# A change to a kernel

A Trainium2 kernel in Tile. Each change is traced through the code before it is run; then its result is given, and at the end why.

## The inputs

From the reference program:

~~~python
kernel_name = 'mk_conv_attn_hybrid_d4_conv_nchw256_a631f3'
~~~

The reference program's inputs, by name, type and shape:

~~~text
x: float32 [2, 256, 32, 32]
L0_conv_Wq: float32 [256, 256]
L0_conv_bq: float32 [256]
L0_conv_Wk: float32 [256, 256]
L0_conv_bk: float32 [256]
L0_conv_Wv: float32 [256, 256]
L0_conv_bv: float32 [256]
L0_conv_Wo: float32 [256, 256]
L0_conv_bo: float32 [256]
L1_conv_gn_w: float32 [256]
L1_conv_gn_b: float32 [256]
L1_conv_w_in: float32 [1536, 256]
L1_conv_w_out: float32 [256, 512]
L1_conv_b_out: float32 [256]
L2_attn_w_qkv: float32 [768, 256]
L2_attn_b_qkv: float32 [768]
L2_attn_rel_pos: float32 [8, 127]
L2_attn_w_out: float32 [256, 256]
L2_attn_b_out: float32 [256]
L2_ffn_Wr: float32 [256, 8]
L2_ffn_br: float32 [8]
L2_ffn_ln_g: float32 [8, 256]
L2_ffn_ln_b: float32 [8, 256]
L2_ffn_W1: float32 [8, 256, 1024]
L2_ffn_b1: float32 [8, 1024]
L2_ffn_W2: float32 [8, 1024, 256]
L2_ffn_b2: float32 [8, 256]
L3_attn_Wt: float32 [256, 32]
L3_attn_Wx: float32 [256, 32]
L3_attn_bh: float32 [32]
L3_attn_Wa: float32 [32, 1]
L3_attn_ba: float32 [1]
L3_ffn_gate_w: float32 [256, 8]
L3_ffn_gate_b: float32 [8]
L3_ffn_W1: float32 [8, 256, 512]
L3_ffn_b1: float32 [8, 512]
L3_ffn_W2: float32 [8, 512, 256]
L3_ffn_b2: float32 [8, 256]
~~~

## The kernel

This version passes the check below. Parts that the changes do not touch are left out, as marked.

~~~python
from contextlib import ExitStack
import numpy as np
import concourse.bacc as bacc
import concourse.bass as bass
import concourse.tile as tile
from concourse import mybir
from concourse._compat import with_exitstack
from concourse.ap import dram_disjoint_views
from concourse.bass_utils import run_bass_kernel_spmd
from concourse.masks import make_identity
F32 = mybir.dt.float32
BF16 = mybir.dt.bfloat16
# ... lines 13 to 16 left out
AX = mybir.AxisListType
PSUM = bass.MemoryType.PSUM
P = 128
B, C, N = 2, 256, 1024
T = B * N
NT = T // P
CC = C // P
CH = 512
NCH = T // CH
CHUNKS = NCH * (2 + 4)
WIN = 64
SHIFT = WIN // 2
E = 8
# ... lines 30 to 35 left out
def drain(steps):
    while True:
        try:
            next(steps)
        except StopIteration as end:
            return end.value
class Steps:
    def __init__(self, steps):
        self.steps, self.done, self.value = steps, False, None
    def step(self):
        try:
            next(self.steps)
        except StopIteration as end:
            if not self.done:
                self.done, self.value = True, end.value
    def drain(self):
        while not self.done:
            self.step()
def broadcast(ap, shape):
    return ap.unsqueeze(len(shape) - 1).to_broadcast(shape)
class Stack:
# ... lines 57 to 124 left out
    def attention(self, chunks, pools):
        nc = self.nc
        p_t, p_o, p_r, sb = pools
# ... lines 128 to 131 left out
        def score(n):
# ... lines 133 to 135 left out
            for half in range(2):
                part = slice(64 * half, 64 * half + 64)
# ... lines 138 to 140 left out
            nc.scalar.activation(e, ps, AF.Exp)
# ... lines 142 to 144 left out
            elif j == 1:
# ... lines 146 to 150 left out
        def accumulate(n):
# ... lines 152 to 154 left out
            e = weights.pop(n)
            for r, v in enumerate(c["v"](j)):
                for half in range(2):
                    part = slice(64 * half, 64 * half + 64)
                    nc.tensor.matmul(
                        c["po"][64 * r : 64 * r + 64, half, :], lhsT=v[part, :], rhs=e[part, r, :],
# ... lines 161 to 167 left out
        def divide(c):
# ... lines 169 to 176 left out
            nc.scalar.activation(total, ps, AF.Copy, accum_out=self.added[:, number : number + 1])
# ... lines 178 to 181 left out
            for half in (slice(0, CH // 2), slice(CH // 2, CH)):
                nc.vector.reciprocal(den[:, half], total[:, half])
                nc.vector.tensor_tensor(to[:, half], o[:, 0, half], den[:, half], ALU.mult)
            nc.gpsimd.tensor_tensor(inverses, inverses, den, ALU.add)
        todo = {}
        later = lambda at, *fs: todo.setdefault(at, []).extend(fs)
        at = 0
        for i, c in enumerate(chunks):
# ... lines 190 to 192 left out
            later(at + 2, lambda c=c: divide(c))
            later(at + 4, c["finish"])
            for k, extras in c.get("extras", {}).items():
                later(c["at"] + k, *extras)
            if i + 1 < len(chunks):
                later(at - 4, chunks[i + 1]["prepare"])
        chunks[0]["prepare"]()
        scored = 0
        for n in range(at + 5):
            ahead = 2 if 0 < n < at and steps[n][1] == 0 else 1
            while scored < min(n + ahead + 1, at):
                score(scored)
                scored += 1
            if n < at:
                accumulate(n)
            for f in todo.pop(n, []):
                f()
        nc.vector.tensor_reduce(self.extremes[:, 1:2], inverses, AX.X, ALU.max)
    def attention_pools(self, ctx):
        pool = lambda name, bufs: ctx.enter_context(self.tc.tile_pool(name=name, bufs=bufs, space=PSUM))
        sb = ctx.enter_context(self.tc.tile_pool(name="att_sb", bufs=2, side="right"))
        return pool("p_t", 2), pool("p_o", 1), pool("p_r", 2), sb
    def verdict(self):
# ... lines 216 to 218 left out
        with self.tc.tile_pool(name="vd_ps", bufs=1, space=PSUM) as psum:
# ... lines 220 to 223 left out
            nc.vector.tensor_reduce(most, ps, AX.X, ALU.max)
        ok = tl("ok", [1, n + 1])
        for r, limit in enumerate((2.0**60, 2.0**40, 2.0**40, -(2.0**-60))):
# ... lines 227 to 229 left out
        nc.vector.tensor_reduce(good, ok, AX.X, ALU.min)
# ... lines 231 to 239 left out
    def front(self, xT, weights, tokens, done):
# ... lines 241 to 243 left out
        with ExitStack() as ctx:
            first = ExitStack()
            pool = lambda on, name, **kw: on.enter_context(tc.tile_pool(name=name, **{"bufs": 1, **kw}))
# ... lines 247 to 253 left out
            v0 = big.tile([P, NT, 4, 64], F32, name="v")
# ... lines 255 to 274 left out
            def chunk0(t, o):
                def finish():
                    if o == CC - 1:
                        output0(t)
                    if (t, o) == (NCH - 1, CC - 1):
                        first.close()
                        tokens()
                        pools1.append(pool(ctx, "l1_late", side="right"))
                cols = slice(t * CH, (t + 1) * CH)
                return {
                    "prepare": lambda: None,
                    "n": 4 * NT,
                    "q": lambda: q0[:, o, cols],
                    "k": lambda j: [
                        k0[64 * r : 64 * r + 64, j // NT, (j % NT) * P : (j % NT + 1) * P] for r in range(2)
                    ],
                    "v": lambda j: [v0[:, j % NT, j // NT, :]] * 2,
                    "o": lambda: q0[:, o, cols],
                    "finish": finish,
                }
            w1 = pool(ctx, "l1_w", side="right")
            pools1 = [pool(ctx, "l1_early", side="right")]
            two = pool(ctx, "l1_two", bufs=2, side="right")
# ... lines 298 to 321 left out
            def values(b, i):
                ps = bank()
                for c in range(CC):
                    nc.tensor.matmul(
                        ps, lhsT=xn[b][:, c, i * P : (i + 1) * P], rhs=w_in[:, c, 2 * HID :],
                        start=(c == 0), stop=(c == CC - 1),
                    )
                nc.scalar.copy(v[b][:, i, :], ps)
# ... lines 330 to 353 left out
            def chunk1(b, pair, t):
# ... lines 355 to 357 left out
                def finish():
                    if pair == PAIRS - 1 and t == N // CH - 1:
                        output1(b)
                        done(b, bank)
# ... lines 362 to 366 left out
                return {
# ... lines 368 to 375 left out
                    "finish": finish,
# ... lines 377 to 379 left out
            for b, at, first_step, apart in ((0, NCH, 8, 4), (1, NCH * CC + 5, N // P - 2, 1)):
                ready = [lambda b=b: norm(b), *(lambda b=b, i=i: values(b, i) for i in range(N // P))]
                ready += [lambda: None, lambda b=b: heads(b, 0)]
                for i, f in enumerate(ready):
                    step = first_step + apart * i
                    for c in chunks[at:]:
                        if step < c["n"]:
                            c.setdefault("extras", {}).setdefault(step, []).append(f)
# ... lines 388 to 390 left out
    def project0(self, pool, psum, xT, weights, to):
# ... lines 392 to 414 left out
        for t in range(NCH):
# ... lines 416 to 427 left out
            for o in range(CC):
                ps = project(wk, o, t)
                for r in range(2):
                    mine, other = (slice(64 * a, 64 * a + 64) for a in (r, 1 - r))
                    to = k[mine, 2 * o + r, cols]
                    if r:
                        nc.scalar.activation(to, ps[mine], AF.Identity, bias=bk[mine, o : o + 1])
# ... lines 435 to 483 left out
    def window_attention(self, t, u, uT, weights, amid):
        tc, nc = self.tc, self.nc
        H, D = 8, 32
        Q = P // D
        with ExitStack() as ctx:
            w = ctx.enter_context(tc.tile_pool(name="wa_w", bufs=1))
            sb = ctx.enter_context(tc.tile_pool(name="wa_sb", bufs=2))
            psum = lambda name, bufs: ctx.enter_context(tc.tile_pool(name=name, bufs=bufs, space=PSUM))
# ... lines 492 to 500 left out
            for i in range(NT):
# ... lines 502 to 504 left out
            bias = w.tile([P, Q, CC, WIN], F32, name="bias")
# ... lines 506 to 511 left out
            for o in range(CC):
                nc.vector.tensor_copy(bias[:, :, o, :], turned[:, o * Q : (o + 1) * Q, ::-1])
            nc.vector.tensor_copy(last, bias)
# ... lines 515 to 519 left out
            def project(g, part):
                to, first, name = ((q, 0, "qh"), (k, CC, "kh"))[part]
                to[g] = sb.tile([P, CC, CH], F32, name=name)
                for o in range(CC):
# ... lines 524 to 531 left out
                    nc.scalar.activation(to[g][:, o, :], ps, AF.Identity, bias=bias_of)
# ... lines 533 to 542 left out
            def scores(g):
# ... lines 544 to 554 left out
                for n in range(4):
                    i = 4 * g + n
                    l = sb.tile([P, Q, CC, WIN], F32, name="l", bufs=9)
                    of = last if (i + 1) % (N // P) == 0 else bias
                    nc.vector.scalar_tensor_tensor(
                        l, s[:, :, n], float(D) ** -0.5, of, ALU.mult, ALU.add
                    )
                    nc.scalar.activation(l, l, AF.Exp)
                    e[i] = l
            spare = []
            def free(k=0):
                if not spare:
                    s = p_s.tile([P, Q, 4, CC, WIN], F32, name="ps_s")
                    spare.extend(s[:, a].rearrange("p n o q -> p (n o q)") for a in range(Q))
                spare.append(spare.pop(0))
                return spare[-1]
            outs = {}
            def values(i):
                to = av[:, :, i % 2]
                l, va = e.pop(i), v.pop(i)
                for a in range(Q):
                    for r in range(2):
                        rows = slice(WIN * r, WIN * (r + 1))
                        nc.tensor.matmul(
                            to[D * a : D * (a + 1), r, 1, :], lhsT=self.ones[rows, 0:D],
                            rhs=l[rows, a], start=True, stop=True,
                        )
                for o in range(CC):
                    for a in range(Q):
                        h = o * Q + a
                        for r in range(2):
                            rows = slice(WIN * r, WIN * (r + 1))
                            nc.tensor.matmul(
                                to[D * a : D * (a + 1), r, 0, WIN * o : WIN * (o + 1)],
                                lhsT=va[rows, D * h : D * (h + 1)], rhs=l[rows, a, o, :], start=True, stop=True,
                            )
                rec = inverse[:, i]
                turn = lambda x: x.rearrange("p r (o q) -> p o r q", o=CC)
                nc.vector.reciprocal(rec, turn(to[:, :, 1, :]))
                outs[i] = sb.tile([P, CC, 2, WIN], F32, name="oT")
                nc.vector.tensor_tensor(outs[i], turn(to[:, :, 0, :]), rec, ALU.mult)
            def output(i):
                oT = outs.pop(i)
# ... lines 598 to 607 left out
            for i in range(NT):
                values(i)
# ... lines 610 to 614 left out
            output(NT - 1)
            amid(NT - 1, None, free)
    def start_extreme(self, ctx):
        pool = ctx.enter_context(self.tc.tile_pool(name="inv", bufs=1, side="right"))
        self.inverse = pool.tile([P, NT, 2, 2, WIN], F32, name="inverse")
    def extreme(self):
        nc = self.nc
        nc.vector.tensor_reduce(self.extremes[:, 0:1], self.added, AX.X, ALU.max)
        every = self.inverse.rearrange("p i o r q -> p (i o r q)")
        nc.vector.tensor_reduce(self.extremes[:, 2:3], every, AX.X, ALU.max)
        nc.vector.tensor_reduce(self.extremes[:, 3:4], every, AX.X, ALU.min, negate=True)
    def tables(self):
# ... lines 627 to 629 left out
        tmp = ctx.enter_context(self.tc.tile_pool(name="dp_tmp", bufs=1))
# ... lines 631 to 645 left out
        before = tmp.tile([P, P], F32, name="dp_before")
# ... lines 647 to 650 left out
        self.before = tl("before_bf", [P, P], BF16)
        nc.vector.tensor_copy(self.before, before)
        W = N // P * E
# ... lines 654 to 659 left out
        later = tmp.tile([W, W + E], F32, name="dp_later")
        nc.vector.tensor_scalar(later, d, 0.0, None, ALU.is_gt)
        self.earlier = tl("earlier", [W, W + E], BF16)
        nc.vector.tensor_tensor(self.earlier, same, later, ALU.mult)
# ... lines 664 to 671 left out
    def route(self, pool, bank, uT, wr, br, normalise, top):
        nc = self.nc
        J = uT.shape[2] // CH
        NT = 4 * J
        shape = [P, NT, E]
# ... lines 677 to 695 left out
        one = tl("rt_one", [P, NT])
# ... lines 697 to 702 left out
        nc.vector.tensor_reduce(one, lg, AX.X, ALU.max)
        nc.vector.tensor_tensor(lg, lg, broadcast(one, shape), ALU.subtract)
        nc.scalar.activation(lg, lg, AF.Exp)
        nc.vector.tensor_reduce(one, lg, AX.X, ALU.add)
# ... lines 707 to 710 left out
        for k, hot in enumerate((h0, h1)):
            nc.vector.tensor_reduce(top[:, k, :], left, AX.X, ALU.max)
            nc.vector.tensor_tensor(eq, left, broadcast(top[:, k, :], shape), ALU.is_equal)
            nc.vector.tensor_tensor(eq, eq, over_tokens(rank), ALU.mult)
            nc.vector.tensor_reduce(one, eq, AX.X, ALU.max)
# ... lines 716 to 720 left out
        if normalise:
            nc.vector.tensor_tensor(one, top[:, 0, :], top[:, 1, :], ALU.add)
            nc.vector.reciprocal(one, one)
            nc.vector.tensor_tensor(top, top, one.unsqueeze(1).to_broadcast([P, 2, NT]), ALU.mult)
        return h0, h1
    def dispatch(self, pool, keep, bank, hots, before=None):
        nc = self.nc
        tl = lambda name, shape, dtype=F32: pool.tile(shape, dtype, name=f"dp_{name}")
        NT = N // P
        W = NT * E
# ... lines 731 to 744 left out
        number, end, start = (tl(n, [P, kinds, E], F32) for n in ("number", "end", "start"))
# ... lines 746 to 753 left out
        if before is None:
# ... lines 755 to 757 left out
            kept = [keep.tile([P, 2, E], F32, name="dp_kept"), keep.tile([P, 2, E], F32, name="dp_kept_n")]
            nc.vector.tensor_copy(kept[0], number)
            nc.vector.tensor_copy(kept[1][:, 0], ps[:, W:])
            nc.vector.tensor_copy(kept[1][:, 1], some)
            first = 0
        else:
            kept = before[3]
            nc.vector.tensor_copy(number[:, 0:2], kept[0])
            nc.vector.tensor_tensor(n, ps[:, W:], kept[1][:, 0], ALU.add)
            blocks(some, n, BLOCK - 1)
            less(number[:, 2], some, kept[1][:, 1], 1)
            first = 1
        flat = lambda a: a.rearrange("p k e -> p (k e)")
        nc.vector.tensor_tensor_scan(flat(end), self.ones[:, 0 : kinds * E], flat(number), 0.0, ALU.mult, ALU.add)
        nc.vector.tensor_tensor(start, end, number, ALU.subtract)
# ... lines 773 to 777 left out
        else:
            less(low_at, start[:, 1], number[:, 0], BLOCK)
            nc.vector.tensor_tensor(low_at, low_at, kept[1][:, 0], ALU.add)
            less(limit, kept[1][:, 0], kept[1][:, 1], BLOCK)
# ... lines 782 to 785 left out
        past = flat(tl("at_lo1", [P, NT, P], BF16))[0:1, 0 : all_blocks * kinds * E]
        past = past.rearrange("p (b k) -> p b k", k=kinds * E)
        expert_i = keep.tile([1, all_blocks], I32, name="expert_i")
        nc.vector.tensor_tensor(
            past, flat(end)[0:1].unsqueeze(1).to_broadcast([1, all_blocks, kinds * E]),
# ... lines 791 to 793 left out
        nc.vector.tensor_reduce(expert, past, AX.X, ALU.add)
        nc.vector.tensor_copy(expert_i, expert)
        nc.vector.tensor_scalar(expert_i, expert_i, E - 1, None, ALU.bitwise_and)
        shape = [P, NT, E]
# ... lines 798 to 805 left out
        slot = tl("slot", [P, 2, NT])
        mine = tl("mine", shape)
        for k in range(2):
            nc.vector.tensor_tensor(mine, place, hots[k], ALU.mult)
            nc.vector.tensor_reduce(slot[:, k, :], mine, AX.X, ALU.add)
        slot_i, low_i = tl("slot_i", [P, 2, NT], I32), tl("low_i", [P, 2, NT], I32)
# ... lines 812 to 814 left out
        low, high = tl("low", [P, 2, NT], BF16), tl("high", [P, 2, NT], BF16)
# ... lines 816 to 818 left out
        for k in range(2):
            yield
            at_lo = tl(f"at_lo{k}", [P, NT, P], BF16)
            nc.vector.tensor_tensor(
                at_lo, self.iota_lo.unsqueeze(1).to_broadcast([P, NT, P]),
                low[:, k, :].unsqueeze(2).to_broadcast([P, NT, P]), ALU.is_equal,
            )
            wide = [P, NT, all_blocks]
            at_hi = tl("at_hi", wide, BF16)
            what = tl(f"what{k}", [P, NT, 2, all_blocks], BF16)
# ... lines 829 to 833 left out
            for i in range(NT):
                nc.tensor.matmul(
                    got, lhsT=at_lo[:, i, :], rhs=what[:, i], start=(k == 0 and i == 0), stop=(k == 1 and i == NT - 1)
                )
        yield
        table = keep.tile([P, 2, all_blocks], F32, name="dp_table")
# ... lines 840 to 846 left out
        gives, takes = (keep.tile([P, all_blocks], U32, name=n) for n in ("gives", "takes"))
# ... lines 848 to 854 left out
        return takes, gives, expert_i, kept, table
    def experts(self, pools, banks, rows, given, slots, w1, w2, hid, scaled):
# ... lines 857 to 861 left out
        wp, sb = pools
# ... lines 863 to 877 left out
        def fetch_second(b):
            second[b] = wp.tile([P, w2.shape[2]], F32, name="w2", tag="w2")
            nc.sync.dma_start(out=second[b], in_=w2[bass.ds(ids.pop(b), 1)].rearrange("o p x -> p (o x)"))
        def turn(b):
            x, a = tokens.pop(b), first[b]
            ps = banks["x"]()[:, 0:C].rearrange("p (c n) -> p c n", c=CC)
            for c in range(CC):
                nc.tensor.transpose(ps[:, c, :], x[:, c * P : (c + 1) * P], self.ident)
            xT = sb.tile([P, CC, P], F32, name="xgT")
            at = CC * hid + HB
            if scaled:
                for c in range(CC):
                    nc.vector.tensor_scalar(
                        xT[:, c, :], ps[:, c, :], a[:, at + c : at + c + 1],
                        a[:, at + CC + c : at + CC + c + 1], ALU.mult, ALU.add,
                    )
            else:
                nc.vector.tensor_copy(xT, ps)
            inputs[b] = xT
# ... lines 897 to 906 left out
        def middle(b, n):
            h = raw.pop((b, n))
# ... lines 909 to 912 left out
            for j in range(CH // P):
                at = CC * hid + n * (CH // P) + j
                cols = slice(j * P, (j + 1) * P)
                nc.scalar.activation(hidden[b, n][:, cols], ps[:, cols], AF.Gelu, bias=first[b][:, at : at + 1])
        def down(b, n):
            if n == 0:
                sums[b] = banks["y"]()[:, 0:C]
            h = hidden.pop((b, n))
# ... lines 921 to 926 left out
            if n == HH - 1:
                y = sb.tile([P, C], F32, name="y", bufs=3)
                nc.vector.tensor_tensor(y, sums.pop(b), second.pop(b)[:, HB * C : (HB + 1) * C], ALU.add)
# ... lines 930 to 938 left out
        for k in range(-3, len(parts)):
            if k + 3 < len(parts) and parts[k + 3][1] == 0:
                turn(parts[k + 3][0])
# ... lines 942 to 964 left out
    UNITS = 32
    ROWS = P // UNITS
    GROUPS, FOURS = P // UNITS, UNITS // ROWS
    def additive_weights(self, w):
        nc = self.nc
        U, R, M = self.UNITS, self.ROWS, self.FOURS
        aa = {}
        for n in ("wt", "wx"):
            aa[n] = w.tile([P, CC, R, U], F32, name=f"sb_{n}")
            for r in range(R):
                nc.sync.dma_start(
                    out=aa[n][:, :, r, :], in_=self.ins[n].rearrange("(c p) u -> p c u", p=P)
                )
        for n in ("bh", "wa"):
            aa[n] = w.tile([P, 1], F32, name=f"sb_{n}")
            for r in range(R):
                nc.sync.dma_start(out=aa[n][r * U : (r + 1) * U, :], in_=self.ins[n])
        aa["ba"] = self.load_row(w, "ba")
        aa["pick"] = w.tile([P, M, U], F32, name="pick")
        nc.gpsimd.memset(aa["pick"], 0.0)
        flat = aa["pick"].rearrange("p m i -> p (m i)")
        for r in range(R):
            rows = slice(r * U, (r + 1) * U)
            nc.vector.tensor_copy(
                flat[rows, r : r + (M - 1) * (U + R) + 1 : U + R], aa["wa"][rows].to_broadcast([U, M])
            )
        self.additive_bound(w)
        aa["qb"] = w.tile([P, NT, U], F32, name="qb")
        aa["kT"] = w.tile([P, T], F32, name="kT")
        return aa
    def additive_project(self, aa, g, uT, bank):
        nc = self.nc
        U, R = self.UNITS, self.ROWS
        for n in ("wt", "wx"):
            ps = bank(0)
            for c in range(CC):
                nc.tensor.matmul(
                    ps, lhsT=aa[n][:, c].rearrange("p r u -> p (r u)"), rhs=uT[:, c, g * CH : (g + 1) * CH],
                    start=(c == 0), stop=(c == CC - 1),
                )
            if n == "wx":
                nc.vector.tensor_copy(aa["kT"][:, g * CH : (g + 1) * CH], ps)
                continue
            view = ps.rearrange("p (k r) -> p k r", r=R)
            for r in range(R):
                rows = slice(r * U, (r + 1) * U)
                nc.vector.tensor_scalar(
                    aa["qb"][rows, 4 * g : 4 * g + 4, :].rearrange("p i k -> p (i k)"),
                    view[rows, :, r], aa["bh"][rows], None, ALU.add,
                )
    def additive_attention(self, ctx, aa, t, u, light, done):
        tc, nc = self.tc, self.nc
        U, R, J, M = self.UNITS, self.ROWS, self.GROUPS, self.FOURS
        sb = ctx.enter_context(tc.tile_pool(name="aa_sb", bufs=1))
        p_e, p_t = (ctx.enter_context(tc.tile_pool(name=f"aa_{n}", bufs=1, space=PSUM)) for n in "et")
        groups = [(i, m) for i in range(NT) for m in range(M)]
        summed, scored = {}, {}
        def keys_and_queries(n, j):
            i, m = groups[n]
            b = i // (N // P)
            return aa["kT"][:, b * N : (b + 1) * N], aa["qb"][:, i, j * M + m : j * M + m + 1]
# ... lines 1026 to 1030 left out
        def tangents(n):
            h = summed[n]
            if light(n):
                keys, query = keys_and_queries(n, 0)
                nc.scalar.activation(h[:, 0, :], keys, AF.Tanh, bias=query)
                nc.scalar.activation(h[:, 1:, :], h[:, 1:, :], AF.Tanh)
            else:
                nc.scalar.activation(h, h, AF.Tanh)
        def score(n):
            i, m = groups[n]
            if m == 0:
                scored[i] = p_e.tile([P, 2, CH], F32, name="ps_e")
            h = summed.pop(n)
            for a in range(2):
                for j in range(J):
                    nc.tensor.matmul(
                        scored[i][U * j : U * (j + 1), a, :], lhsT=aa["pick"][:, m, :],
                        rhs=h[:, j, a * CH : (a + 1) * CH], start=(m == 0), stop=(m == M - 1),
                    )
        turned = {}
        def turn(i, p, a):
            if a == 0:
                turned[i] = sb.tile([P, N // P, P], F32, name="ptT")
            pt = p_t.tile([P, 4, P], F32, name="ps_pt")
            for j in range(4):
                nc.tensor.transpose(pt[:, j, :], p[:, (4 * a + j) * P : (4 * a + j + 1) * P], self.ident)
            nc.vector.tensor_copy(turned[i][:, 4 * a : 4 * a + 4, :], pt)
        def values(i, rec):
            b = i // (N // P)
            ptT = turned.pop(i)
            av = p_t.tile([P, 4, P], F32, name="ps_pt").rearrange("p k q -> p (k q)")[:, 0:C]
            for j in range(N // P):
                nc.tensor.matmul(
                    av, lhsT=ptT[:, j, :], rhs=u[:, b * (N // P) + j, :],
# ... lines 1065 to 1071 stand in the diff
            if n + 2 < len(groups):
# ... lines 1073 to 1094 stand in the diff
        nc = self.nc
        U = self.UNITS
        row = w.tile([1, U + 1], F32, name="ab_row")
        nc.sync.dma_start(out=row[:, 0:U], in_=self.ins["wa"].rearrange("u o -> o u"))
        nc.sync.dma_start(out=row[:, U:], in_=self.ins["ba"].unsqueeze(0))
        size = w.tile([1, U + 1], F32, name="ab_size")
        nc.vector.scalar_tensor_tensor(size, row, -1.0, row, ALU.mult, ALU.max)
        nc.vector.tensor_reduce(self.bound, size, AX.X, ALU.add)
    def image(self, xT, b):
        nc = self.nc
        for c in range(CC):
            src = self.ins["x"][b, c * P : (c + 1) * P, :]
            nc.sync.dma_start(out=xT[:, c, b * N : (b + 1) * N - SHIFT], in_=src[:, SHIFT:])
            nc.scalar.dma_start(out=xT[:, c, (b + 1) * N - SHIFT : (b + 1) * N], in_=src[:, :SHIFT])
    def run(self):
        tc, nc, ins = self.tc, self.nc, self.ins
        PER = N // P
        with ExitStack() as ctx:
            window = ExitStack()
            xw = window.enter_context(tc.tile_pool(name="wa_in", bufs=1, side="right"))
            with tc.tile_pool(name="xT", bufs=1, side="right") as xp:
                xT = xp.tile([P, CC, T], F32, name="xT")
                self.image(xT, 0)
                have, windows = {}, []
                def weights():
                    windows.extend(self.window_weights(xw))
                    return self.layer1_weights(xp)
                def tokens():
                    tok = ctx.enter_context(tc.tile_pool(name="tok", bufs=1))
                    for name, shape in (
                        ("t", [P, NT, C]), ("u", [P, NT, C]), ("uT", [P, CC, T]), ("mv", [P, 4, NT, 2])
                    ):
                        have[name] = tok.tile(shape, F32, name=name)
                def stats(which, i):
                    self.token_stats(have["mv"][:, which, i], have["t"][:, i])
                def norm(which, g, bank):
                    tiles = slice(4 * g, 4 * g + 4)
                    t, u, uT, mv = (have[n] for n in ("t", "u", "uT", "mv"))
                    rs = self.normalise(u[:, tiles], t[:, tiles], mv[:, which, tiles], 1e-5)
                    self.to_channels(uT[:, :, g * CH : (g + 1) * CH], u[:, tiles], bank)
                    return mv[:, which, tiles, 1], rs
                def norms(which, b, bank):
                    tiles = slice(b * PER, (b + 1) * PER)
                    t, u, uT, mv = (have[n] for n in ("t", "u", "uT", "mv"))
                    for i in range(tiles.start, tiles.stop):
                        stats(which, i)
                    rs = self.normalise(u[:, tiles], t[:, tiles], mv[:, which, tiles], 1e-5)
                    for g in range(tiles.start // 4, tiles.stop // 4):
                        self.to_channels(uT[:, :, g * CH : (g + 1) * CH], u[:, 4 * g : 4 * g + 4], bank)
                    return mv[:, which, tiles, 1], rs
                def done(b, bank):
                    for i in range(b * PER, (b + 1) * PER):
                        ps = bank(0)[:, 0:C].rearrange("p (c d) -> p c d", c=CC)
                        for c in range(CC):
                            nc.tensor.transpose(ps[:, c, :], xT[:, c, i * P : (i + 1) * P], self.ident)
                        to = have["t"][:, i, :].rearrange("p (c d) -> p c d", c=CC)
                        if i % 2:
                            nc.scalar.copy(to, ps)
                        else:
                            nc.vector.tensor_copy(to, ps)
                    norms(0, b, bank)
                self.front(xT, weights, tokens, done)
                t, u, uT = (have[n] for n in ("t", "u", "uT"))
                self.tables()
            aa = self.additive_weights(ctx.enter_context(tc.tile_pool(name="aa_w", bufs=1)))
            enter = lambda on, name, **kw: on.enter_context(tc.tile_pool(name=name, **{"bufs": 1, **kw}))
            def in_turn(pool, tag, n):
                return lambda k=0: pool.tile([P, CH], F32, name=f"bk_{tag}", tag=tag, bufs=n)
            keep = [[enter(ctx, f"keep{layer}{b}") for b in range(B)] for layer in range(2)]
            lists = enter(ctx, "lists")
            routers = []
            for weight, bias in (("wr", "br"), ("gate_w", "gate_b")):
                pool = enter(ctx, f"w_{weight}")
                routers.append((self.router(pool, weight), self.load_row(pool, bias)))
# ... lines 1169 to 1173 left out
            top = [[keep[layer][b].tile([P, 2, PER], F32, name="top") for b in range(B)] for layer in range(2)]
            def ready(layer, b, bank, before=None):
# ... lines 1176 to 1193 left out
                return (yield from self.dispatch(lists, keep[layer][b], bank, hots, before and before.value))
            inv = ExitStack()
            self.start_extreme(inv)
            now = {}
            bank = lambda k=0: now["bank"](k)
            ahead = Steps(ready(0, 0, bank))
            def amid(i, of, free):
                if i < NT - 5:
                    now["bank"] = of
                    if i >= PER:
                        ahead.step()
                    return
                now["bank"] = free
                for _ in range(3):
                    ahead.step()
                if i == NT - 1:
                    ahead.drain()
            self.window_attention(t, u, uT, windows, amid)
            sb = enter(ctx, "ex_sb", bufs=2)
            main = enter(ctx, "ex_ps", space=PSUM)
            banks = {tag: in_turn(main, tag, n) for tag, n in (("x", 1), ("h", 2), ("t", 1), ("y", 1))}
            def mixture(layer, wp, rows, given, count, slots):
                names = ("l2_w1", "l2_w2") if layer == 0 else ("l3_w1", "l3_w2")
                return self.experts(
                    (wp, sb), banks, rows, dram_disjoint_views(given[:, :], count), slots,
                    *(ins[n] for n in names), 1024 if layer == 0 else 512, layer == 0,
                )
            def third(b, slots):
                return mixture(1, wp, lambda _: rows[1][b], given[0][b], BLOCKS, lambda _: slots)
            def prepare(b, bank, *queues):
                for i in range(b * PER, (b + 1) * PER):
                    self.combine(sb, t[:, i], all_given[b * 2 * N : (b + 1) * 2 * N], top[0][b], i - b * PER, queues)
                    stats(2, i)
                    yield
                for g in range(2 * b, 2 * b + 2):
                    norm(2, g, bank)
# ... lines 1230 to 1236 stand in the diff
                    if i % 4 != 3:
                        continue
                    at = (i - 3) * P
                    for c in range(CC):
                        ps = bank()
                        for k in range(4):
                            nc.tensor.transpose(
# ... lines 1244 to 1250 stand in the diff
                        nc.sync.dma_start(out=to[:, at + SHIFT : at + SHIFT + n], in_=y[:, :n])
                        if n < CH:
                            nc.sync.dma_start(out=to[:, : CH - n], in_=y[:, n:])
            with ExitStack() as side:
                bank = in_turn(enter(side, "side_ps", space=PSUM), "m", 3)
                now["bank"] = bank
                ahead.drain()
                weights = ExitStack()
                self.extreme()
                inv.close()
                window.close()
                wp = enter(weights, "ex_w2", bufs=2, side="right")
                other = Steps(ready(0, 1, bank, ahead))
                second = Steps(mixture(
                    0, wp, lambda b: rows[0][0] if b < SURE else all_rows, all_given, BOTH, lambda b: (ahead if b < SURE else other).value
                ))
                for k in range(2 * BLOCKS + 3):
                    if k > 1:
                        other.step()
                    if k == 2 * SURE - 5:
                        other.drain()
                    second.step()
                for k, _ in enumerate(prepare(0, bank, nc.sync, nc.scalar)):
                    if k >= PER:
                        second.step()
            with ExitStack() as ad:
                half = PER * self.FOURS
                bank = banks["h"]
                then = Steps(prepare(1, bank, nc.sync, nc.sync))
                routed = Steps(ready(1, 0, bank))
                first = None
                for n in self.additive_attention(
                    ad, aa, t, u, lambda n: half - 14 <= n < half + 20, lambda i: stats(3, i)
                ):
                    if n < half - 2:
                        if n % 2 == 0:
                            second.step()
                        if n > half - 15:
                            second.drain()
                            then.step()
                        if n == half - 3:
# ... lines 1292 to 1298 stand in the diff
                            first = Steps(third(0, routed.value))
                        if n % 3 == 0:
                            first.step()
            with ExitStack() as side:
                bank = in_turn(enter(side, "side_ps2", space=PSUM), "m", 3)
                other = Steps(ready(1, 1, bank))
                while not other.done:
# ... lines 1306 to 1316 stand in the diff
        self.image(xT, 1)
        self.layer0(xT)
        self.layer1(xT, *weights())
        tokens()
        with self.tc.tile_pool(name="tok_ps", bufs=4, space=PSUM) as psum:
            for b in range(B):
                done(b, lambda k: psum.tile([P, CH], F32, name="tr"))
    def attention(self, chunks, pools):
        nc = self.nc
        p_s, p_t, p_o, p_r, sb = pools
        def scan(chunk):
            q, k = chunk["q"](), chunk["k"]()
            nk = k.shape[1]
            nm = self.small.tile([P, 4], F32, name="nm")
            for s in range(4):
                m = self.small.tile([P, nk // CH], F32, name="m", tag=f"m{nk}")
                for j in range(nk // CH):
                    ps = p_s.tile([P, CH], F32, name="ps_scan")
                    nc.tensor.matmul(
                        ps, lhsT=q[0:64, s * P : (s + 1) * P], rhs=k[0:64, j * CH : (j + 1) * CH],
                        start=True, stop=True,
                    )
                    nc.vector.tensor_reduce(m[:, j : j + 1], ps, AX.X, ALU.max)
                nc.vector.tensor_reduce(nm[:, s : s + 1], m, AX.X, ALU.max, negate=True)
            return nm
        def row(chunk, nm):
            q = chunk["q"]()
            ps = p_r.tile([P, CH], F32, name="ps_row")
            for s in range(4):
                nc.tensor.transpose(ps[0:1, s * P : (s + 1) * P], nm[:, s : s + 1], self.ident)
            nc.vector.tensor_copy(q[64:65, :], ps[0:1, :])
        def weigh(chunk, after):
            q, k, v = chunk["q"](), chunk["k"](), chunk["v"]
            n = k.shape[1] // P
            po = p_o.tile([P, CH], F32, name="ps_o")
            ready = []
            def accumulate():
                i, e = ready.pop(0)
                nc.tensor.matmul(po, lhsT=v(i), rhs=e, start=(i == 0), stop=(i == n - 1))
            for i in range(n):
# ... lines 1357 to 1359 left out
                nc.scalar.activation(e, ps, AF.Exp)
# ... lines 1361 to 1365 left out
            while ready:
# ... lines 1367 to 1370 left out
            chunk["finish"]()
# ... lines 1372 to 1374 left out
        for i, chunk in enumerate(chunks):
# ... lines 1376 to 1384 left out
        sb = ctx.enter_context(self.tc.tile_pool(name="att_sb", bufs=2))
        return pool("p_s", 3), pool("p_t", 2), pool("p_o", 2), pool("p_r", 1), sb
    def layer0(self, xT):
        tc, nc = self.tc, self.nc
        with ExitStack() as ctx:
# ... lines 1390 to 1397 left out
            v = big.tile([P, NT, 4, 128], F32, name="v")
            nc.gpsimd.memset(kT[64:65, :], 1.0)
            nc.gpsimd.memset(v[:, :, :, 64:128], 1.0)
            with tc.tile_pool(name="l0_xn", bufs=1) as xp, tc.tile_pool(
                name="l0_ps", bufs=4, space=PSUM
            ) as psum:
# ... lines 1404 to 1433 left out
                for weight, bias, to, scale in ((wk, bk, kT, 1.0), (wq, bq, qT, 0.125)):
                    for o in range(CC):
                        for t in range(NCH):
# ... lines 1437 to 1443 left out
                            for r in range(2):
                                at = (2 * o + r) * T + t * CH
                                half = slice(64 * r, 64 * r + 64)
                                nc.vector.tensor_scalar(
                                    to[0:64, at : at + CH], ps[half, :], bias[half, o : o + 1],
                                    scale, ALU.add, ALU.mult,
                                )
                for i in range(NT):
# ... lines 1452 to 1474 left out
            def chunk(t, h):
# ... lines 1476 to 1479 left out
                return {
# ... lines 1481 to 1483 left out
                    "v": lambda i: v[:, i % NT, i // NT, :],
                    "o": lambda: outs[t][64 * (h % 2) : 64 * (h % 2) + 64, h // 2, :],
                    "finish": lambda: output(t) if h == 3 else None,
                }
            self.attention([chunk(t, h) for t in range(NCH) for h in range(4)], pools)
    def layer1(self, xT, w_in, w_out, gn_w, gn_b, b_out):
        tc, nc = self.tc, self.nc
        HEADS, HID = 8, 512
        with ExitStack() as ctx:
# ... lines 1493 to 1571 left out
            def chunk(b, h, t):
# ... lines 1573 to 1578 left out
                return {
# ... lines 1580 to 1584 left out
                    "finish": lambda: output(b) if h == HEADS - 1 and t == N // CH - 1 else None,
# ... lines 1586 to 1591 left out
    def window_attention(self, t, u, uT, weights, amid):
        tc, nc = self.tc, self.nc
        H, D = 8, 32
        with ExitStack() as ctx:
            w = ctx.enter_context(tc.tile_pool(name="wa_w", bufs=1))
            sb = ctx.enter_context(tc.tile_pool(name="wa_sb", bufs=2))
            psum = lambda name, bufs: ctx.enter_context(tc.tile_pool(name=name, bufs=bufs, space=PSUM))
# ... lines 1599 to 1605 left out
            bias = w.tile([P, H, WIN], F32, name="bias")
# ... lines 1607 to 1612 left out
            nc.vector.tensor_copy(bias, turned[:, :, ::-1])
            nc.vector.tensor_copy(last, bias)
# ... lines 1615 to 1620 left out
            def project(g):
                q[g] = sb.tile([D, H, CH], F32, name="qh")
                k[g] = sb.tile([D, H, CH], F32, name="kh")
                for o in range(2 * CC):
# ... lines 1625 to 1630 left out
                    for r in range(4):
                        to = (q if o < CC else k)[g][:, (o % CC) * 4 + r, :]
                        rows = slice(D * r, D * (r + 1))
                        if r % 2:
                            nc.scalar.activation(to, ps[rows, :], AF.Identity, bias=b_qk[rows, o : o + 1])
                        else:
                            nc.vector.tensor_scalar(to, ps[rows, :], b_qk[rows, o : o + 1], None, ALU.add)
            def scores(i):
# ... lines 1639 to 1662 left out
                nc.vector.scalar_tensor_tensor(
                    l, s, float(D) ** -0.5, last if (i + 1) % (N // P) == 0 else bias, ALU.mult, ALU.add
                )
                m = self.small.tile([P, H], F32, name="wa_m")
                nc.vector.tensor_reduce(m, l, AX.X, ALU.max)
                nc.vector.tensor_tensor(l, l, broadcast(m, [P, H, WIN]), ALU.subtract)
                for r in range(2):
                    rows = slice(WIN * r, WIN * (r + 1))
                    nc.scalar.activation(probs[i % 2][rows, :, rows], l[rows], AF.Exp)
            def values(i):
                pt = p_pt.tile([P, H, P], F32, name="ps_pt")
                for h in range(H):
                    nc.tensor.transpose(pt[:, h, :], probs[i % 2][:, h, :], self.ident)
                ptT = sb.tile([P, H, P], F32, name="ptT")
                nc.scalar.copy(ptT[:, 0 : H // 2], pt[:, 0 : H // 2])
                nc.vector.tensor_copy(ptT[:, H // 2 :], pt[:, H // 2 :])
                av = p_av.tile([P, H, D + 1], F32, name="ps_av")
                for h in range(H):
                    nc.tensor.matmul(av[:, h, :], lhsT=ptT[:, h, :], rhs=v[i][:, h, :], start=True, stop=True)
                rec = self.small.tile([P, H], F32, name="wa_rec")
                nc.vector.reciprocal(rec, av[:, :, D])
                o = sb.tile([P, H, D], F32, name="o")
                nc.vector.tensor_tensor(o, av[:, :, 0:D], broadcast(rec, [P, H, D]), ALU.mult)
                o = o.rearrange("p h d -> p (h d)")
                tr = p_mm.tile([P, CC, P], F32, name="ps_mm")
                for c in range(CC):
                    nc.tensor.transpose(tr[:, c, :], o[:, c * P : (c + 1) * P], self.ident)
                oT = sb.tile([P, CC, P], F32, name="oT")
                nc.scalar.copy(oT, tr)
                ps = p_mm.tile([P, C], F32, name="ps_mm")
                for c in range(CC):
                    nc.tensor.matmul(
                        ps, lhsT=oT[:, c, :], rhs=w_out[:, c, :], start=(c == 0), stop=(c == CC - 1)
                    )
                y = sb.tile([P, C], F32, name="y")
                nc.vector.tensor_tensor(y, ps, b_out, ALU.add)
                nc.gpsimd.tensor_tensor(t[:, i, :], t[:, i, :], y, ALU.add)
            scores(0)
            for i in range(NT):
# ... lines 1702 to 1715 stand in the diff
        pass
    def start_extreme(self, ctx):
        pass
    def extreme(self):
        pass
@with_exitstack
def stack_kernel(ctx: ExitStack, tc: tile.TileContext, ins, out):
    stack = Stack(ctx, tc, ins, out)
    stack.run()
    with tc.If(stack.verdict() == 0):
        with ExitStack() as again:
            General(again, tc, ins, out).run()
def _columns(a):
    return np.asarray(a).reshape(-1, P).T
def _by_partition(a):
    return a.reshape(E, -1, P, a.shape[2]).transpose(0, 2, 1, 3).reshape(E, P, -1)
def _first(w1, *vectors):
    return np.concatenate([_by_partition(w1), *(_by_partition(v[:, :, None]) for v in vectors)], axis=2)
def _second(w2, b2):
    return np.concatenate([_by_partition(w2), np.repeat(b2[:, None, :], P, axis=1)], axis=2)
def _laid_out(i):
    a = {k: np.asarray(v) for k, v in i.items()}
    return {
        "x": a["x"].reshape(B, C, N),
        "wq": a["L0_conv_Wq"].T,
        "wk": a["L0_conv_Wk"].T,
        "wv": a["L0_conv_Wv"].T,
        "wo": a["L0_conv_Wo"].T,
        "bq": _columns(a["L0_conv_bq"]),
        "bk": _columns(a["L0_conv_bk"]),
        "bv": a["L0_conv_bv"],
        "bo": _columns(a["L0_conv_bo"]),
        "gn_w": _columns(a["L1_conv_gn_w"]),
        "gn_b": _columns(a["L1_conv_gn_b"]),
# ... lines 1750 to 1768 left out
        "ba": a["L3_attn_ba"],
# ... lines 1770 to 1788 left out
~~~

## The check

Each version is built for the chip and then run in the instruction-level simulator with its race detector on. The run must end, and the outputs must be finite and agree with the reference within bounds. A version can fail by a data race, a semaphore race, a deadlock, NaN or inf, wrong values, a read of memory that it has not written, or a refusal by the build. The simulator fills memory that was never written with NaN and refuses most reads of bytes that still belong to an earlier tile. Tile gives a tile its slot at its first write; tiles of one tag take their slots in the order in which the code first writes them, while other ready work may be reordered; a deadlock over slots is found when the kernel is built.

## Change 1, to the kernel above

~~~diff
--- before.py
+++ after.py
@@ -1065,7 +1065,33 @@
                     start=(j == 0), stop=(j == N // P - 1),
                 )
             nc.vector.scalar_tensor_tensor(t[:, i, :], av, rec, t[:, i, :], ALU.mult, ALU.add)
-        soft = {}
+        soft, due = {}, {}
+        later = lambda n, *fs: due.setdefault(n, []).extend(fs)
+        def softmax(*tiles):
+            for i in tiles:
+                soft[i] = self.additive_softmax(aa, *kept.pop(i))
+        def finish(i):
+            values(i, soft.pop(i)[1])
+            done(i)
+        kept = {}
+        def keep(i, aside):
+            p, pe = sb.tile([P, N], F32, name="p", bufs=2), scored.pop(i).rearrange("p a b -> p (a b)")
+            if aside:
+                for a in range(2):
+                    nc.vector.tensor_copy(p[:, a * CH : (a + 1) * CH], pe[:, a * CH : (a + 1) * CH])
+            kept[i] = p, (p if aside else pe)
+        for i in range(NT):
+            n = (i + 1) * M
+            aside = i % 2 == 0 and i < NT - 2
+            later(n, lambda i=i, aside=aside: keep(i, aside))
+            if aside:
+                continue
+            tiles = (i,) if i >= NT - 2 else (i - 1, i)
+            later(n, lambda tiles=tiles: softmax(*tiles))
+            for k, tile_of in enumerate(tiles):
+                later(n + 2 + 3 * k, lambda i=tile_of: turn(i, soft[i][0], 0))
+                later(n + 3 + 3 * k, lambda i=tile_of: turn(i, soft[i][0], 1))
+                later(n + 4 + 3 * k, lambda i=tile_of: finish(i))
         add(0)
         add(1)
         for n in range(len(groups) + 5):
@@ -1073,22 +1099,19 @@
                 add(n + 2)
             if n < len(groups):
                 tangents(n)
-            i, m = n // M - 1, n % M
-            if i >= 0 and m == 0:
-                soft[i] = self.additive_softmax(aa, sb, scored.pop(i))
+            todo = due.pop(n, [])
+            if n % M == 0:
+                while todo:
+                    todo.pop(0)()
             if n < len(groups):
                 score(n)
-            if i >= 0 and m in (2, 3):
-                turn(i, soft[i][0], m - 2)
-            if i >= 0 and m == 4:
-                values(i, soft.pop(i)[1])
-                done(i)
+            for f in todo:
+                f()
             yield n
-    def additive_softmax(self, aa, sb, pe):
+    def additive_softmax(self, aa, p, pe):
         nc = self.nc
         s, rec = (self.small.tile([P, 1], F32, name=f"aa_{n}") for n in ("s", "rec"))
-        p = sb.tile([P, N], F32, name="p")
-        nc.scalar.activation(p, pe.rearrange("p a b -> p (a b)"), AF.Exp, bias=aa["ba"], accum_out=s)
+        nc.scalar.activation(p, pe, AF.Exp, bias=aa["ba"], accum_out=s)
         nc.vector.reciprocal(rec, s)
         return p, rec
     def additive_bound(self, w):
@@ -1230,7 +1253,7 @@
                     yield
                     self.additive_project(aa, g, uT, bank)
                     yield
-            def end(b, bank):
+            def end(b, bank, of):
                 for i in range(PER):
                     self.combine(sb, t[:, b * PER + i], given[0][b], top[1][b], i, (nc.sync, nc.scalar))
                     yield
@@ -1244,7 +1267,7 @@
                                 ps[:, k * P : (k + 1) * P], t[:, b * PER + i - 3 + k, c * P : (c + 1) * P],
                                 self.ident,
                             )
-                        y = sb.tile([P, CH], F32, name="y_f")
+                        y = of.tile([P, CH], F32, name="y_f")
                         nc.scalar.copy(y, ps)
                         to = self.out[b, c * P : (c + 1) * P, :]
                         n = min(CH, N - SHIFT - at)
@@ -1292,7 +1315,7 @@
                             then.drain()
                             weights.close()
                             wp = enter(weights, "ex_w3", bufs=3, side="right")
-                    elif n > half + 4 and not routed.done:
+                    elif n > half + 6 and not routed.done:
                         routed.step()
                     elif routed.done:
                         if first is None:
@@ -1306,11 +1329,12 @@
                     other.step()
                     first.step()
                 first.drain()
-                ending = Steps(end(0, bank))
+                of = enter(side, "outputs", bufs=2)
+                ending = Steps(end(0, bank, of))
                 for _ in third(1, other.value):
                     ending.step()
                 ending.drain()
-                drain(end(1, bank))
+                drain(end(1, bank, of))
             weights.close()
 class General(Stack):
     def front(self, xT, weights, tokens, done):
@@ -1702,14 +1726,13 @@
                 if i + 1 < NT:
                     scores(i + 1)
                 values(i)
-    def additive_softmax(self, aa, sb, pe):
+    def additive_softmax(self, aa, p, pe):
         nc = self.nc
         m, nb, s, rec = (self.small.tile([P, 1], F32, name=f"aa_{n}") for n in ("m", "nb", "s", "rec"))
-        nc.vector.tensor_reduce(m, pe, AX.XY, ALU.max)
+        nc.vector.tensor_reduce(m, pe, AX.X, ALU.max)
         nc.vector.tensor_tensor(m, m, aa["ba"], ALU.add)
         nc.vector.scalar_tensor_tensor(nb, m, -1.0, aa["ba"], ALU.mult, ALU.add)
-        p = sb.tile([P, N], F32, name="p")
-        nc.scalar.activation(p, pe.rearrange("p a b -> p (a b)"), AF.Exp, bias=nb, accum_out=s)
+        nc.scalar.activation(p, pe, AF.Exp, bias=nb, accum_out=s)
         nc.vector.reciprocal(rec, s)
         return p, rec
     def additive_bound(self, w):
~~~

### Trace

1. The hunks in order.
 - `additive_attention`: a `due` schedule replaces the fixed turn and values tests. New `keep`, `softmax` and `finish`. Tag `p` in `aa_sb` goes to bufs=2. DVE copies of `ps_e` (2 banks) are added for some tiles.
 - Loop body: work due at n is run before `score(n)` when `n % M == 0`, else after it.
 - `Stack.additive_softmax`: takes `p, pe`, allocates no `p`, and reads `pe` directly.
 - `end`: third argument `of`, and `y_f` comes from it.
 - Run loop: `half + 4` becomes `half + 6`.
 - Final side block: new pool `outputs`, bufs=2.
 - `General.additive_softmax`: same signature change, `AX.XY` becomes `AX.X`.

2. Constants. U=32, R=4, J=4, M=UNITS//ROWS=8, NT=16, so there are 128 groups and the loop runs n=0..132. `half` = 8*8 = 64.

3. Schedule, first trips. For i=0, n=8 and aside is true, so only `keep(0)` is due. For i=1, n=16: `keep(1)`, then `softmax(0,1)`; turn(0) at 18 and 19, finish(0) at 20, turn(1) at 21 and 22, finish(1) at 23. Middle, i=7, n=64: 66, 67, 68 for tile 6 and 69, 70, 71 for tile 7. Last: i=13 gives n=112 with finishes at 116 and 119. i=14 is not aside (14 < 14 is false), n=120, finish 124. i=15 has n=128, turns at 130 and 131, finish at 132. The range ends at 132 inclusive, so no tile is lost. The default arguments `i=i`, `tiles=tiles`, `i=tile_of` fix the late-binding question.

4. Is `scored[i]` ready and still held when `keep(i)` reads it? `score(8i+7)` issues the last `stop=(m == M - 1)` matmul on the trip before n=8(i+1). At the multiple of 8, `while todo: todo.pop(0)()` runs before `score(n)` asks for the new `ps_e`. In the aside case both halves are copied by `nc.vector.tensor_copy(p[:, ...], pe[:, ...])`. Otherwise the Exp of `softmax` reads PSUM on the same trip: `keep(1)` appends first, `softmax` second. For (0,1), Exp of tile 0 reads SBUF and Exp of tile 1 reads PSUM. Both precede the first write of the next `ps_e`, so its single buffer is released by already issued readers. No cycle. After the while loop `todo` is empty, so nothing is run twice.

5. Operands of the new copies. Each source is [P, 512] fp32, one 2 KiB bank, and the destination is SBUF fp32. The Trainium skill, on PSUM, lets VectorE read PSUM and warns of two engines in one bank × quadrant at once. The PE writes of that bank come before the copy through the data dependency, and the next ones after it through the slot release. Tile makes these waits. Legal and ordered.

6. In-place Exp: for aside tiles `activation(p, pe)` has in and out the same [P, 1024] range with exact overlap, one stream, element by element. The code already does this in `activation(h, h, AF.Tanh)`. `accum_out=s` is a separate tile. The DVE copies are ordered before it by the read-after-write on `p`. The values are finite fp32 copies, so no rounding is added.

7. Slots of tag `p`. First writes: p0 at n=8 (copy), p1 at n=16 (Exp), p2 at n=24 (copy), p3 at n=32. p2 needs p0's slot, whose last readers are the transposes at n=18 and 19. p3 needs p1's, read at 21 and 22. Near the end: p12 at 104, p13 at 112, p14 at 120 needs p12 (read at 114, 115), p15 at 128 needs p13 (read at 117, 118). All readers come earlier in the code, so two slots suffice. In a pair the even tile was first written 8 trips before, so the first-write order equals the `tile()` order.

8. Tag `ptT` with one buffer: turn(0) fills it at 18 and 19, values(0) reads it at 20, turn(1) first writes it at 21. `ps_pt` is one bank: each use is evacuated before the next request in code order. At 20, `values` takes it for `av`, and the `scalar_tensor_tensor` reads it before 21. Closed.

9. Small tiles. Now `rec` of tile 0 and of tile 1 are both alive from n=16: values(0) reads the first at 20, and values(1) reads the second at 23. With one buffer for tag `aa_rec`, the second reciprocal would wait on a later DVE instruction. The pool `self.small` is created in lines left out, so its `bufs` is not shown. A clue: `General`'s `scan` returns an `nm` that lives past its call until `row`, which suits a pool with more than one buffer. At most two recs live together: rec2 (n=32) follows rec0's read at 20. Two buffers suffice. This stays open but no printed line supports a failure. `s` is consumed immediately by its reciprocal.

10. The hand-over at b=0. `routed` is `ready(1, 0)`, which needs `stats(3, i)` for tiles 0 to 7. Could it start too early? `done(7)` runs inside `finish(7)` at n=71, before `yield 71`; the new test `n > half + 6` first holds at n=71. Exactly on time. The old threshold, n=69, would have preceded it. If `ready` normalises over `u` of b=0, the last read of that half by `values(7)` is also traced at 71 before the step. In program order the old data are read first, and the dependence is tracked.

11. Steps left for `routed`: n=71..132 gives 62 against 64 before. `first` would stay None only if `ready(1,0)` needed 62 or more. The printed yields in `dispatch` are one per k plus one. The rest is left out, but two fewer of 64 is slight. A `first` that advances less is completed by `first.drain()`.

12. b=1. `then.drain()` at n=61 traces `prepare(1)` before `add(64)` at n=62, as before. Tiles 6 and 7 finish at 68 and 71, and touch `t[:, 6]` and `t[:, 7]`, while `prepare(1)` wrote tiles 8 to 15. Disjoint, and earlier in code.

13. Space. `p` is 1024*4 = 4096 bytes, one more buffer adds 4096 in `aa_sb`. `y_f` is 512*4 = 2048 bytes in `ex_sb` with bufs=2, so 4096 bytes leave `ex_sb`, which is open at the same time. Net change during the attention is 0. Later `outputs` takes 4096 bytes when `aa_sb` has been closed by the exit of `ad`. So the peak does not grow. PSUM is unchanged: 5 banks in `ex_ps`, 2 in `ps_e`, 1 in `ps_pt`, 8 in all.

14. `outputs` is entered on `side` after `side_ps2`, and closes with it before `weights.close()`, whose pool is on the right side. Both callers of `end` pass `of`. `y` is written by `nc.scalar.copy` in full before the DMAs read `y[:, :n]` and `y[:, n:]`. Two rotating slots, as before.

15. `General.additive_softmax`: `pe` is now 2-D, [P, 1024], either through `rearrange("p a b -> p (a b)")` or as the tile `p`. `AX.X` over it is the whole row, as `AX.XY` was over [P, 2, 512]. The max is taken before the in-place Exp overwrites `p`, in code order with a tracked dependency.

16. Weighing. The riskiest access is the `routed` start against the later finish of tile 7, closed by `n > half + 6` with finish at 71 before the yield. The only open point is the depth of `self.small`. Space balances to the byte, slots rotate without a cycle and operands are legal. The forecast is a pass.

Verdict before the run: it passes the check (chance of passing: 88 in 100).

### Result

The version passed the check.

## Why change 1 passed

A near version read memory that it had not written, or went out of bounds:

~~~text
RuntimeError: Attempt to read data for sbuf tensor mv_6870 (id: 613) accessed memory that's potentially conflicting with
  - k_105 (line 253, id: 19)
~~~

From that version to this one:

~~~diff
--- before.py
+++ after.py
@@ -1316,5 +1316,5 @@
                             weights.close()
                             wp = enter(weights, "ex_w3", bufs=3, side="right")
-                    elif n > half + 4 and not routed.done:
+                    elif n > half + 6 and not routed.done:
                         routed.step()
                     elif routed.done:
~~~

The riskiest place is the start of `ready(1, 0)`. The callback `lambda i: stats(3, i)` fills `mv[:, 3, i]` for a tile only inside `done(i)`. The new schedule pairs tiles: tiles 6 and 7 share the softmax at n=64, tile 6 finishes at 68, and tile 7 finishes at 4 + 3 trips after 64, at n=71. Before the change, `if i >= 0 and m == 4` finished tile 7 at n=68, so `n > half + 4`, first true at 69, was enough.

The line that keeps it right is `elif n > half + 6 and not routed.done:`. It first holds at n=71, and `for f in todo: f()` has already run `finish(7)` before `yield n`.

The near version differs only in `half + 4`. It steps `routed` at 69, two trips before tile 7's statistics are written. Its message names a read of `mv` over bytes conflicting with the earlier `k`: that part of `mv` had not been written and still lay over old data. The body of `ready` is left out, so the instruction that reads it is likely in its normalising step. The deciding rule comes from the code and the message: Tile orders accesses in traced order, so a read traced before its write gets no wait on it.

On a chip. No chip run of this version is shown, and a pass in the simulator leaves that open.

The trace in hindsight. The forecast was right. Step 10 decided it: finish of tile 7 at n=71, threshold first met at 71, old threshold at 69. The near run confirms that reasoning. Recounted: 128 groups, n to 132, the last finish at 132, 62 against 64 `routed` trips, PSUM 5 + 2 + 1 = 8 banks, and 4096 bytes moved each way all agree with the code. Step 9 rested on the unprinted depth of `self.small`, with only a clue from `scan`. The pass settles that no slot cycle arises there. Steps 10 and 11 also leaned on the left-out body of `ready`; the pass settles both.

To carry over. When a change delays the work that writes per-tile results, recompute the trip of the last write and compare it with the first trip at which any consumer gated by a loop-index threshold is traced.
